# A change to a kernel

A Trainium2 kernel in Tile for eight cores. Each change is traced through the code before it is run; then its result is given, and at the end why.

## The inputs

From the reference program:

~~~python
kernel_name = 'mk_seq_postln_d1_jaxref_r8_63142f'
~~~

The reference program's inputs, by name, type and shape, before any split over the cores:

~~~text
L0_attn_x: bfloat16 [16, 512, 128]
L0_attn_Wq: bfloat16 [128, 128]
L0_attn_bq: bfloat16 [128]
L0_attn_Wk: bfloat16 [128, 128]
L0_attn_bk: bfloat16 [128]
L0_attn_Wv: bfloat16 [128, 128]
L0_attn_bv: bfloat16 [128]
L0_attn_Wo: bfloat16 [128, 128]
L0_attn_bo: bfloat16 [128]
L0_ffn_Wg: bfloat16 [128, 8]
L0_ffn_We: bfloat16 [8, 128, 128]
L0_ffn_be: bfloat16 [8, 128]
~~~

## The kernel

This version passes the check below.

~~~python
import numpy as np
import ml_dtypes
from contextlib import ExitStack
import concourse.bass as bass
from concourse import mybir
BF = mybir.dt.bfloat16
F32 = mybir.dt.float32
AF = mybir.ActivationFunctionType
OP = mybir.AluOpType
AX = mybir.AxisListType
ET = mybir.EngineType
bf16 = ml_dtypes.bfloat16
def input_shard_spec():
    return {"L0_attn_x": (("core_a", "core_b", "hbm"), None, None)}
def _consts():
    c = {}
    I = np.eye(128, dtype=np.float32)
    R = np.zeros((128, 128), np.float32)
    for h in range(16):
        for d in range(8):
            if d < 4:
                R[h * 8 + d + 4, h * 8 + d] = -1.0
            else:
                R[h * 8 + d - 4, h * 8 + d] = 1.0
    C = I - 1.0 / 128
    row0 = np.zeros((128, 128), np.float32)
    row0[0] = 1.0
    c["mats"] = np.concatenate([I, R], 1).astype(bf16)
    c["mats2"] = np.concatenate([C, np.zeros((128, 8)), np.full((128, 1), 1 / 128, np.float32), row0], 1).astype(bf16)
    theta = 1250.0 ** (-2.0 * np.arange(4) / 8)
    pos = np.arange(1, 513)
    ang = theta[:, None].astype(np.float32) * pos[None, :].astype(np.float32)
    cos = np.tile(np.cos(ang), (32, 1))
    sin = np.tile(np.sin(ang), (32, 1))
    s = 1 / np.sqrt(8.0)
    cs = np.stack([cos * s, sin * s, cos, sin], 1).astype(bf16)
    c["cs"] = np.stack([cs[:, :, :256], cs[:, :, 256:]], 0)
    km = np.zeros((128, 16), np.float32)
    for p in range(128):
        km[p, p // 8] = 1
    c["km"] = km
    return c
def kernel(tc, ins, outs):
    nc = tc.nc
    K = _consts()
    x, out = ins["L0_attn_x"], outs[0]
    d_mats = nc.inline_tensor(K["mats"], name="c_mats")
    d_mats2 = nc.inline_tensor(K["mats2"], name="c_mats2")
    d_cs = nc.inline_tensor(K["cs"], name="c_cs")
    d_km = nc.inline_tensor(K["km"], name="c_km")
    W = {k: ins["L0_attn_" + k] for k in ("Wq", "Wk", "Wv", "Wo", "bq", "bk", "bv", "bo")}
    with ExitStack() as es:
        cp = es.enter_context(tc.sbuf_pool(name="const", bufs=1))
        wk = es.enter_context(tc.sbuf_pool(name="work", bufs=2))
        sm = es.enter_context(tc.sbuf_pool(name="small", bufs=2))
        pp = es.enter_context(tc.sbuf_pool(name="ptiles", bufs=22))
        U = [(0, 0, (0, 1)), (0, 1, (0, 1)), (1, 0, (0, 1)), (1, 1, (0,)), (1, 1, (1,))]
        ps_s = es.enter_context(tc.psum_pool(name="ps_s", bufs=2))
        ps_o = es.enter_context(tc.psum_pool(name="ps_o", bufs=1))
        ps_m = es.enter_context(tc.psum_pool(name="ps_m", bufs=3))
        mats = cp.tile([128, 256], BF, name="mats")
        ident, rotm = mats[:, 0:128], mats[:, 128:256]
        M = cp.tile([128, 265], BF, name="M")
        cen, row0 = M[:, 0:128], M[:, 137:265]
        xs = [cp.tile([128, 2, 128], BF, name=f"xs{u}") for u in range(4)]
        w_sb = {k: cp.tile([128, 128], BF, name="w" + k) for k in ("Wq", "Wk", "Wv", "Wo")}
        cs = [cp.tile([128, 4, 256], BF, name=f"cs{i}") for i in range(2)]
        km = cp.tile([128, 16], F32, name="km")
        we = cp.tile([128, 8, 128], BF, name="we")
        bcol = {k: cp.tile([128, 1], BF, name="c" + k) for k in ("bq", "bk", "bv", "bo")}
        beS = cp.tile([128, 2, 128], BF, name="beS")
        def ldx(eng, u):
            eng.dma_start(out=xs[u][:], in_=x[u // 2, (u % 2) * 256:(u % 2) * 256 + 256].rearrange("(t p) d -> p t d", p=128))
        def ldb(eng, k):
            eng.dma_start(out=bcol[k][:], in_=W[k].rearrange("(p o) -> p o", o=1))
        nc.sync.dma_start(out=mats[:], in_=d_mats[:, :])
        nc.scalar.dma_start(out=w_sb["Wq"][:], in_=W["Wq"][:, :])
        ldx(nc.sync, 0)
        nc.scalar.dma_start(out=w_sb["Wk"][:], in_=W["Wk"][:, :])
        ldb(nc.sync, "bq")
        ldb(nc.scalar, "bk")
        nc.scalar.preload_act_table_set("natural_log_exp_and_others")
        nc.sync.dma_start(out=cs[0][:], in_=d_cs[0])
        nc.sync.dma_start(out=km[:], in_=d_km[:, :])
        nc.sync.dma_start(out=w_sb["Wv"][:], in_=W["Wv"][:, :])
        ldx(nc.sync, 1)
        nc.sync.dma_start(out=cs[1][:], in_=d_cs[1])
        ldx(nc.sync, 2)
        ldx(nc.sync, 3)
        nc.sync.dma_start(out=M[:], in_=d_mats2[:, :])
        nc.sync.dma_start(out=M[:, 128:136], in_=ins["L0_ffn_Wg"][:, :])
        nc.sync.dma_start(out=w_sb["Wo"][:], in_=W["Wo"][:, :])
        ldb(nc.sync, "bv")
        ldb(nc.sync, "bo")
        va = [cp.tile([128, 2, 16, 9], BF, name=f"va{u}") for u in range(4)]
        kM = [cp.tile([128, 16, 256], BF, name=f"kM{u}") for u in range(4)]
        onesm = cp.tile([128, 512], BF, name="onesm")
        nc.vector.memset(onesm[:], 1.0)
        nc.gpsimd.memset(va[0][:], 1.0)
        nc.gpsimd.memzero(kM[2][:])
        nc.gpsimd.memset(va[2][:], 1.0)
        nc.gpsimd.memset(va[1][:], 1.0)
        nc.gpsimd.memzero(kM[1][:])
        nc.gpsimd.memset(va[3][:], 1.0)
        nc.gpsimd.memzero(kM[3][:])
        nc.gpsimd.dma_start(out=we[:], in_=ins["L0_ffn_We"].rearrange("e d h -> d e h"))
        nc.gpsimd.memzero(beS[:])
        for i in range(2):
            nc.gpsimd.dma_start(out=beS[8 * i:8 * i + 8, i, :], in_=ins["L0_ffn_be"][:, :])
        epsc = cp.tile([128, 2], F32, name="epsc")
        nc.vector.memset(epsc[:, 0:1], 1e-5)
        nc.vector.memset(epsc[:, 1:2], 1e-10)
        dpad = [cp.tile([128, 128], BF, name=f"dpad{i}") for i in range(2)]
        for t in dpad:
            nc.gpsimd.memzero(t[:])
        brow = cp.tile([128, 138], BF, name="brow")
        nc.gpsimd.memzero(brow[:])
        wqT = cp.tile([128, 256], BF, name="wqT")
        wkT = cp.tile([128, 256], BF, name="wkT")
        wvT = cp.tile([128, 128], BF, name="wvT")
        woM = cp.tile([128, 138], BF, name="woM")
        brot = cp.tile([128, 2], F32, name="brot")
        bres = cp.tile([128, 1], F32, name="bres")
        csg = cp.tile([128, 8], F32, name="csg")
        xT = [cp.tile([128, 256], BF, name=f"xT{u}") for u in range(4)]
        qT = [cp.tile([128, 256], BF, name=f"qT{u}") for u in range(4)]
        oT = [cp.tile([128, 128 * len(u[2])], BF, name=f"oT{i}") for i, u in enumerate(U)]
        res = [cp.tile([128, len(u[2]), 128], BF, name=f"res{i}") for i, u in enumerate(U)]
        every = [cp.tile([128, 8, 128 * len(u[2])], BF, name=f"every{i}") for i, u in enumerate(U)]
        def mt(shape, dt=F32, nm="m"):
            return ps_m.tile(shape, dt, name=nm, tag="m")
        def wprep(k, dst, n, act):
            p = mt([128, 512])
            nc.tensor.matmul(p[:, :n], w_sb[k][:], mats[:, :n], start=True, stop=True)
            if act:
                nc.scalar.copy(dst[:], p[:, :n])
            else:
                nc.vector.tensor_copy(out=dst[:], in_=p[:, :n])
        def prep_late():
            p = mt([128, 512])
            nc.tensor.matmul(p[:, :137], w_sb["Wo"][:], M[:, :137], start=True, stop=True)
            nc.tensor.matmul(p[:, 256:264], onesm[:, :128], M[:, 128:136], start=True, stop=True)
            nc.vector.tensor_copy(out=woM[:, :137], in_=p[:, :137])
            nc.vector.tensor_copy(out=csg[:], in_=p[:, 256:264])
            yield
            yield
            p = mt([128, 512])
            nc.tensor.matmul(p[:1, :137], bcol["bo"][:], M[:, :137], start=True, stop=False)
            nc.tensor.matmul(p[:1, :137], bcol["bv"][:], woM[:, :137], start=False, stop=True)
            nc.vector.tensor_copy(out=brow[:1, :137], in_=p[:1, :137])
            p = mt([128, 512])
            nc.tensor.matmul(p[:, :1], cen, bcol["bo"][:], start=True, stop=False)
            nc.tensor.matmul(p[:, :1], woM[:, 0:128], bcol["bv"][:], start=False, stop=True)
            nc.vector.tensor_copy(out=bres[:], in_=p[:, :1])
            yield
        def xpose(w, act=False):
            p = mt([128, 2, 128], BF, "mt")
            for i in range(2):
                nc.tensor.transpose(p[:, i], xs[w][:, i], ident)
            nc.vector.tensor_copy(out=xT[w][:], in_=p[:].rearrange("a b c -> a (b c)"))
        def rope_mm(w, src):
            p = mt([128, 2, 256])
            for r in range(2):
                nc.tensor.matmul(p[:, r], src[:, r * 128:(r + 1) * 128], xT[w][:], start=True, stop=True)
            return p
        def rope_dve(w, p, dst, bk, bi, ci):
            t = wk.tile([128, 2, 256], BF, name="ropet")
            for r in range(2):
                bias = bcol[bk][:] if r == 0 else brot[:, bi:bi + 1]
                nc.vector.scalar_tensor_tensor(t[:, r], p[:, r], bias, cs[w % 2][:, ci + r], op0=OP.add, op1=OP.mult)
            nc.vector.tensor_add(dst, t[:, 0], t[:, 1])
        def vproj(w):
            p = mt([128, 2, 128])
            for kb in range(2):
                nc.tensor.matmul(p[:, kb], xT[w][:, kb * 128:(kb + 1) * 128], wvT[:], start=True, stop=True)
            nc.vector.tensor_copy(out=va[w][:, :, :, 0:8], in_=p[:].rearrange("p k (h d) -> p k h d", d=8))
        def proj_q(w):
            xpose(w)
            yield
            rope_dve(w, rope_mm(w, wqT), qT[w][:], "bq", 0, 0)
            yield
        def proj_k(w):
            kk = wk.tile([128, 256], BF, name="kk")
            rope_dve(w, rope_mm(w, wkT), kk[:], "bk", 1, 2)
            for h in range(16):
                nc.sync.dma_start(out=kM[w][8 * h:8 * h + 8, h], in_=kk[8 * h:8 * h + 8, :])
            yield
            vproj(w)
            yield
        def ffn(u, tail=False):
            b, H, qts = U[u]
            nt = len(qts)
            w = b * 2 + H
            o0 = qts[0] * 128
            xTu, oTu = xT[w][:, o0:o0 + 128 * nt], oT[u][:]
            p = mt([128, 512])
            nc.tensor.matmul(p[:, :128 * nt], cen, xTu, start=True, stop=False)
            nc.tensor.matmul(p[:, :128 * nt], woM[:, 0:128], oTu, start=False, stop=True)
            rcT = wk.tile([128, 256], BF, name="rcT")
            nc.vector.tensor_scalar(rcT[:, :128 * nt], p[:, :128 * nt], bres[:], None, op0=OP.add)
            rcv = rcT[:, :128 * nt].rearrange("d (p i) -> d i p", i=nt)
            xv = xTu.rearrange("d (p i) -> d i p", i=nt)
            ov = oTu.rearrange("d (p i) -> d i p", i=nt)
            yield
            r = mt([128, nt, 256])
            for i in range(nt):
                nc.tensor.matmul(r[:, i, :137], row0, brow[:, :137], start=True, stop=False)
                nc.tensor.matmul(r[:, i, :137], xv[:, i], M[:, :137], start=False, stop=False)
                nc.tensor.matmul(r[:, i, :137], ov[:, i], woM[:, :137], start=False, stop=True)
            B = [128, nt, 8]
            lg = sm.tile([128, 2, 8], F32, name="lg")[:, :nt]
            mean = sm.tile([128, 2], F32, name="mean")[:, :nt]
            st = sm.tile([128, 2, 6], F32, name="st")[:, :nt]
            mv = sm.tile([128, 2, 2], F32, name="mv")[:, :nt]
            for i in range(nt):
                nc.vector.bn_stats(st[:, i], r[:, i, 0:128])
            nc.vector.tensor_copy(out=mean, in_=r[:, :, 136])
            for i in range(nt):
                nc.vector.bn_aggr(mv[:, i], st[:, i])
            nc.vector.tensor_tensor(lg, csg[:].unsqueeze(1).to_broadcast(B), mean.unsqueeze(2).to_broadcast(B), op=OP.mult)
            nc.vector.tensor_tensor(lg, r[:, :, 128:136], lg, op=OP.subtract)
            yield
            lnv = sm.tile([128, 2], F32, name="lnv")[:, :nt]
            rstd = sm.tile([128, 2], F32, name="rstd")[:, :nt]
            std = sm.tile([128, 2], F32, name="std")[:, :nt]
            nc.scalar.activation(lnv, mv[:, :, 1], AF.Ln, bias=epsc[:, 0:1])
            nc.scalar.activation(rstd, lnv, AF.Exp, scale=-0.5)
            nc.scalar.activation(std, lnv, AF.Exp, scale=0.5)
            top = sm.tile([128, 2, 8], F32, name="top")[:, :nt]
            for i in range(nt):
                nc.vector.max(top[:, i], lg[:, i])
            e = sm.tile([128, 2, 8], F32, name="e")[:, :nt]
            for i in range(nt):
                nc.vector.tensor_scalar(e[:, i], lg[:, i], top[:, i, 0:1], rstd[:, i:i + 1], op0=OP.subtract, op1=OP.mult)
            yield
            ee = sm.tile([128, 2, 8], F32, name="ee")[:, :nt]
            nc.scalar.activation(ee, e, AF.Exp)
            em = sm.tile([128, 2, 8], F32, name="em")[:, :nt]
            den = sm.tile([128, 2], F32, name="den")[:, :nt]
            for i in range(nt):
                nc.vector.scalar_tensor_tensor(em[:, i], lg[:, i], top[:, i, 1:2], ee[:, i], op0=OP.is_ge, op1=OP.mult)
            nc.vector.reduce_sum(den, em, axis=AX.X)
            rden = sm.tile([128, 2], F32, name="rden")[:, :nt]
            nc.vector.reciprocal(rden, den)
            disp = sm.tile([128, 2, 8], F32, name="disp")[:, :nt]
            nc.vector.tensor_tensor(disp, em, rden.unsqueeze(2).to_broadcast(B), op=OP.mult)
            dp = dpad[u % 2]
            nc.vector.tensor_tensor(dp[:, 0:8 * nt].rearrange("p (a b) -> p a b", b=8), disp, std.unsqueeze(2).to_broadcast(B), op=OP.mult)
            yield
            prod = wk.tile([128, 2, 8, 128], BF, name="prod")
            for i in range(nt):
                for eh in range(2):
                    p = mt([128, 4, 128])
                    nc.tensor.matmul(p[:], rcv[:, i], we[:, eh * 4:eh * 4 + 4], start=True, stop=True)
                    if tail and eh == 1:
                        for k in range(4):
                            nc.scalar.activation(prod[:, i, eh * 4 + k], p[:, k], AF.Copy, scale=disp[:, i, eh * 4 + k:eh * 4 + k + 1])
                    else:
                        nc.vector.tensor_tensor(prod[:, i, eh * 4:eh * 4 + 4], p[:],
                                                disp[:, i, eh * 4:eh * 4 + 4].unsqueeze(2).to_broadcast([128, 4, 128]), op=OP.mult)
                    if eh == 0 and i == nt - 1:
                        p = mt([128, 128], BF, "mt")
                        nc.tensor.transpose(p[:], dp[:], ident)
                        dT = sm.tile([128, 128], BF, name="dT")
                        nc.vector.tensor_copy(out=dT[:], in_=p[:])
                    yield
            acc = mt([128, nt, 128])
            for i in range(nt):
                nc.tensor.matmul(acc[:, i], rcv[:, i], ident, start=True, stop=False)
                nc.tensor.matmul(acc[:, i], dT[:], beS[:, i], start=False, stop=False)
                for ex in range(8):
                    nc.tensor.matmul(acc[:, i], ident, prod[:, i, ex], start=False, stop=(ex == 7))
                if i < nt - 1:
                    yield
            st2 = sm.tile([128, 2, 6], F32, name="st2")[:, :nt]
            mv2 = sm.tile([128, 2, 2], F32, name="mv2")[:, :nt]
            for i in range(nt):
                nc.vector.bn_stats(st2[:, i], acc[:, i])
            for i in range(nt):
                nc.vector.bn_aggr(mv2[:, i], st2[:, i])
            vv = sm.tile([128, 2], F32, name="vv")[:, :nt]
            nc.vector.scalar_tensor_tensor(vv, mv[:, :, 1], 1e-5, mv2[:, :, 1], op0=OP.mult, op1=OP.add)
            yield
            nc.scalar.activation(vv, vv, AF.Ln, bias=epsc[:, 1:2])
            rstd2 = sm.tile([128, 2], F32, name="rstd2")[:, :nt]
            nc.scalar.activation(rstd2, vv, AF.Exp, scale=-0.5)
            for i in range(nt):
                nc.vector.tensor_scalar(res[u][:, i], acc[:, i], mv2[:, i, 0:1], rstd2[:, i:i + 1], op0=OP.subtract, op1=OP.mult)
            with tc.collective(replica_groups=[list(range(8))], shared_outs=[every[u][:]], sems=1) as cc:
                (recv,) = cc.sems
                inc = cc.remote_dma_broadcast_einops(every[u][:], res[u][:].rearrange("p i d -> p (i d)"), remote_sem=recv, repeat="R p f -> S p R f")
                cc.wait_inc(recv, inc, acquire=[every[u][:]])
            if nt == 2:
                ovw = out.rearrange("(r c) (h p i) d -> c h p r (i d)", c=2, h=2, i=2)[b, H]
            else:
                ovw = out.rearrange("(r c) (t p) d -> c t p r d", c=2, p=128)[b, 2 * H + qts[0]]
            nc.sync.dma_start(out=ovw, in_=every[u][:])
            yield
        def mk(u, heads, kb):
            b, H, qts = U[u]
            qs = [q for q in qts if 2 * H + q >= kb]
            w = 128 * len(qs)
            n = 1024 // w
            return [(u, [(h, kb, i * w, w) for i, h in enumerate(heads[g:g + n])]) for g in range(0, len(heads), n)]
        lo, hi = list(range(8)), list(range(8, 16))
        S = []
        for hd in (lo, hi):
            S += mk(0, hd, 0) + mk(0, hd, 1)
        S += mk(1, lo, 0) + mk(1, lo, 1)
        for hd in (lo, hi):
            S += mk(2, hd, 0) + mk(2, hd, 1)
        S += mk(1, lo, 3) + mk(1, lo, 2)
        S += mk(1, hi, 0) + mk(1, hi, 1) + mk(1, hi, 3) + mk(1, hi, 2)
        for hd in (lo, hi):
            S += mk(3, hd, 2) + mk(3, hd, 0) + mk(3, hd, 1)
        for hd in (lo, hi):
            S += mk(4, hd, 3) + mk(4, hd, 0) + mk(4, hd, 1) + mk(4, hd, 2)
        pts = {}
        blk = {}
        po_t = {}
        done_g = set()
        cnt_u = {u: 16 * len(U[u][2]) for u in range(len(U))}
        def emit_scores(n):
            u, s = S[n]
            b, H, qts = U[u]
            sc = ps_s.tile([128, 1024], F32, name="sc")
            q1 = (qts[-1] + 1) * 128
            for h, kb, c0, w in s:
                nc.tensor.matmul(sc[:, c0:c0 + w], kM[b * 2 + kb // 2][:, h, (kb % 2) * 128:(kb % 2) * 128 + 128],
                                 qT[b * 2 + H][:, q1 - w:q1], start=True, stop=True)
            return sc
        def emit_exp(n, sc):
            u, s = S[n]
            b, H, qts = U[u]
            pt = pp.tile([128, 1024], BF, name="pt")
            nc.scalar.activation(pt[:], sc[:], AF.Exp)
            pts[n] = pt
            kb, w = s[0][1], s[0][3]
            q0 = qts[-1] + 1 - w // 128
            for h, _, c0, _ in s:
                for j in range(w // 128):
                    blk[(u, q0 + j, h, kb)] = (n, c0 + 128 * j)
            if 2 * H + q0 == kb:
                v = pt[:].rearrange("p (c x) -> p c x", x=w)[:, :, 0:128]
                nc.gpsimd.affine_select(out=v, in_=v, pattern=[[0, 1024 // w], [1, 128]], compare_op=OP.is_ge,
                                        fill=0.0, base=0, channel_multiplier=-1)
            out_g = []
            for h, _, _, _ in s:
                for q in qts:
                    if (u, q, h) not in done_g and all((u, q, h, k) in blk for k in range(2 * H + q + 1)):
                        done_g.add((u, q, h))
                        out_g.append((u, q, h))
            return out_g
        def emit_pv(g):
            u, q, h = g
            b, H, qts = U[u]
            if u not in po_t:
                po_t[u] = ps_o.tile([128, len(qts), 16, 9], F32, name="po")
            po = po_t[u]
            kbs = sorted(range(2 * H + q + 1), key=lambda k: blk[(u, q, h, k)][0])
            for j, kb in enumerate(kbs):
                n, c0 = blk[(u, q, h, kb)]
                nc.tensor.matmul(po[:, q - qts[0], h, :], pts[n][:, c0:c0 + 128], va[b * 2 + kb // 2][:, kb % 2, h, :],
                                 start=(j == 0), stop=(j == len(kbs) - 1))
            cnt_u[u] -= 1
            if cnt_u[u] == 0:
                f = finish_unit(u)
                next(f)
                bg.append(f)
                bg.append(ffn(u, tail=(u == len(U) - 1)))
            return len(kbs)
        def finish_unit(u):
            nt = len(U[u][2])
            po = po_t[u]
            rs = sm.tile([128, 2, 16], F32, name="rs")[:, :nt]
            nc.vector.reciprocal(rs, po[:, :, :, 8])
            on = wk.tile([128, 2, 16, 8], BF, name="on")[:, :nt]
            nc.vector.tensor_tensor(on, po[:, :, :, 0:8], rs.unsqueeze(3).to_broadcast([128, nt, 16, 8]), op=OP.mult)
            yield
            p = mt([128, 2, 128], BF, "mt")
            for i in range(nt):
                nc.tensor.transpose(p[:, i], on[:, i].rearrange("p h d -> p (h d)"), ident)
            nc.vector.tensor_copy(out=oT[u][:], in_=p[:, :nt].rearrange("a b c -> a (b c)"))
            yield
        from collections import deque
        bg = deque()
        def pump(k):
            while k > 0 and bg:
                try:
                    next(bg[0])
                    k -= 1
                except StopIteration:
                    bg.popleft()
        with tc.manual_schedule(engines={ET.PE, ET.Activation, ET.DVE}):
            p = mt([128, 512])
            for _ in range(5):
                nc.tensor.matmul(p[:], onesm[:, :128], onesm[:], start=True, stop=True)
            wprep("Wq", wqT, 256, True)
            xpose(0)
            wprep("Wk", wkT, 256, True)
            p = mt([128, 512])
            nc.tensor.matmul(p[:, 0:1], rotm, bcol["bq"][:], start=True, stop=True)
            nc.tensor.matmul(p[:, 1:2], rotm, bcol["bk"][:], start=True, stop=True)
            nc.vector.tensor_copy(out=brot[:], in_=p[:, :2])
            pq = rope_mm(0, wqT)
            pk = rope_mm(0, wkT)
            tq = wk.tile([128, 2, 256], BF, name="tq")
            for r in range(2):
                bias = bcol["bq"][:] if r == 0 else brot[:, 0:1]
                nc.scalar.activation(tq[:, r], pq[:, r], AF.Identity, bias=bias)
            kk0 = wk.tile([128, 256], BF, name="kk")
            rope_dve(0, pk, kk0[:], "bk", 1, 2)
            nc.vector.tensor_tensor(tq[:], tq[:], cs[0][:, 0:2], op=OP.mult)
            nc.vector.tensor_add(qT[0][:], tq[:, 0], tq[:, 1])
            def mask0(h, act=False):
                if act:
                    nc.scalar.activation(kM[0][:, h], kk0[:], AF.Copy, scale=km[:, h:h + 1])
                else:
                    nc.vector.tensor_scalar(kM[0][:, h], kk0[:], km[:, h:h + 1], None, op0=OP.mult)
            mask0(0)
            mask0(2, True)
            mask0(1)
            mask0(3, True)
            sc = emit_scores(0)
            for h in (4, 5, 6, 7):
                mask0(h)
            wprep("Wv", wvT, 128, False)
            sc1 = emit_scores(1)
            vproj(0)
            for h in range(8, 16):
                mask0(h)
            gens = {("q", w): proj_q(w) for w in (1, 2, 3)}
            gens.update({("k", w): proj_k(w) for w in (1, 2, 3)})
            for key in (("q", 1), ("q", 2), ("k", 2), ("k", 1)):
                bg.append(gens[key])
            bg.append(prep_late())
            bg.append(gens[("q", 3)])
            bg.append(gens[("k", 3)])
            def require(n):
                u, s = S[n]
                b, H, qts = U[u]
                need = {("q", b * 2 + H)} | {("k", b * 2 + e[1] // 2) for e in s}
                for key in need:
                    while key in gens and gens[key] in bg:
                        pump(1)
            N = len(S)
            pvq = deque()
            scs = {0: sc, 1: sc1}
            for n in range(N):
                new = emit_exp(n, scs.pop(n))
                if n + 1 < N and n + 1 not in scs:
                    require(n + 1)
                    scs[n + 1] = emit_scores(n + 1)
                cnt = 0
                while pvq and pvq[0][0] <= n - 1 and cnt < 12:
                    cnt += emit_pv(pvq.popleft()[1])
                for g in new:
                    pvq.append((n, g))
                pump(1)
            while pvq:
                emit_pv(pvq.popleft()[1])
            pump(10000)
~~~

## The check

Each version is built for the chip and then run in the instruction-level simulator with its race detector on. The run must end, and the outputs must be finite and agree with the reference within bounds. A version can fail by a data race, a semaphore race, a deadlock, NaN or inf, wrong values, a read of memory that it has not written, or a refusal by the build. The simulator fills memory that was never written with NaN and refuses most reads of bytes that still belong to an earlier tile. Tile gives a tile its slot at its first write; tiles of one tag take their slots in the order in which the code first writes them, while other ready work may be reordered; a deadlock over slots is found when the kernel is built.

## Change 1, to the kernel above

~~~diff
--- before.py
+++ after.py
@@ -1,5 +1,6 @@
 import numpy as np
 import ml_dtypes
+from collections import deque
 from contextlib import ExitStack
 import concourse.bass as bass
 from concourse import mybir
@@ -35,9 +36,9 @@
     s = 1 / np.sqrt(8.0)
     cs = np.stack([cos * s, sin * s, cos, sin], 1).astype(bf16)
     c["cs"] = np.stack([cs[:, :, :256], cs[:, :, 256:]], 0)
-    km = np.zeros((128, 16), np.float32)
+    km = np.zeros((128, 4), np.float32)
     for p in range(128):
-        km[p, p // 8] = 1
+        km[p, (p // 8) % 4] = 1
     c["km"] = km
     return c
 def kernel(tc, ins, outs):
@@ -53,11 +54,12 @@
         cp = es.enter_context(tc.sbuf_pool(name="const", bufs=1))
         wk = es.enter_context(tc.sbuf_pool(name="work", bufs=2))
         sm = es.enter_context(tc.sbuf_pool(name="small", bufs=2))
-        pp = es.enter_context(tc.sbuf_pool(name="ptiles", bufs=22))
+        pp = es.enter_context(tc.sbuf_pool(name="ptiles", bufs=14))
+        M_BUFS = 3
         U = [(0, 0, (0, 1)), (0, 1, (0, 1)), (1, 0, (0, 1)), (1, 1, (0,)), (1, 1, (1,))]
         ps_s = es.enter_context(tc.psum_pool(name="ps_s", bufs=2))
         ps_o = es.enter_context(tc.psum_pool(name="ps_o", bufs=1))
-        ps_m = es.enter_context(tc.psum_pool(name="ps_m", bufs=3))
+        ps_m = es.enter_context(tc.psum_pool(name="ps_m", bufs=M_BUFS))
         mats = cp.tile([128, 256], BF, name="mats")
         ident, rotm = mats[:, 0:128], mats[:, 128:256]
         M = cp.tile([128, 265], BF, name="M")
@@ -65,7 +67,7 @@
         xs = [cp.tile([128, 2, 128], BF, name=f"xs{u}") for u in range(4)]
         w_sb = {k: cp.tile([128, 128], BF, name="w" + k) for k in ("Wq", "Wk", "Wv", "Wo")}
         cs = [cp.tile([128, 4, 256], BF, name=f"cs{i}") for i in range(2)]
-        km = cp.tile([128, 16], F32, name="km")
+        km = cp.tile([128, 4], F32, name="km")
         we = cp.tile([128, 8, 128], BF, name="we")
         bcol = {k: cp.tile([128, 1], BF, name="c" + k) for k in ("bq", "bk", "bv", "bo")}
         beS = cp.tile([128, 2, 128], BF, name="beS")
@@ -93,16 +95,13 @@
         ldb(nc.sync, "bv")
         ldb(nc.sync, "bo")
         va = [cp.tile([128, 2, 16, 9], BF, name=f"va{u}") for u in range(4)]
-        kM = [cp.tile([128, 16, 256], BF, name=f"kM{u}") for u in range(4)]
+        kM = [cp.tile([128, 4, 256], BF, name=f"kM{u}") for u in range(4)]
         onesm = cp.tile([128, 512], BF, name="onesm")
         nc.vector.memset(onesm[:], 1.0)
         nc.gpsimd.memset(va[0][:], 1.0)
-        nc.gpsimd.memzero(kM[2][:])
         nc.gpsimd.memset(va[2][:], 1.0)
         nc.gpsimd.memset(va[1][:], 1.0)
-        nc.gpsimd.memzero(kM[1][:])
         nc.gpsimd.memset(va[3][:], 1.0)
-        nc.gpsimd.memzero(kM[3][:])
         nc.gpsimd.dma_start(out=we[:], in_=ins["L0_ffn_We"].rearrange("e d h -> d e h"))
         nc.gpsimd.memzero(beS[:])
         for i in range(2):
@@ -127,87 +126,133 @@
         oT = [cp.tile([128, 128 * len(u[2])], BF, name=f"oT{i}") for i, u in enumerate(U)]
         res = [cp.tile([128, len(u[2]), 128], BF, name=f"res{i}") for i, u in enumerate(U)]
         every = [cp.tile([128, 8, 128 * len(u[2])], BF, name=f"every{i}") for i, u in enumerate(U)]
+        m_live = []
+        def m_free():
+            return len(m_live) < M_BUFS or not m_live[len(m_live) - M_BUFS]
         def mt(shape, dt=F32, nm="m"):
-            return ps_m.tile(shape, dt, name=nm, tag="m")
+            assert m_free()
+            m_live.append(True)
+            return len(m_live) - 1, ps_m.tile(shape, dt, name=nm, tag="m")
+        def mfree(ix):
+            m_live[ix] = False
+        def slots(k=1):
+            while any(len(m_live) + i >= M_BUFS and m_live[len(m_live) + i - M_BUFS] for i in range(k)):
+                yield
         def wprep(k, dst, n, act):
-            p = mt([128, 512])
+            ix, p = mt([128, 512])
             nc.tensor.matmul(p[:, :n], w_sb[k][:], mats[:, :n], start=True, stop=True)
             if act:
                 nc.scalar.copy(dst[:], p[:, :n])
             else:
                 nc.vector.tensor_copy(out=dst[:], in_=p[:, :n])
+            mfree(ix)
         def prep_late():
-            p = mt([128, 512])
+            yield from slots()
+            ix, p = mt([128, 512])
             nc.tensor.matmul(p[:, :137], w_sb["Wo"][:], M[:, :137], start=True, stop=True)
             nc.tensor.matmul(p[:, 256:264], onesm[:, :128], M[:, 128:136], start=True, stop=True)
+            yield
             nc.vector.tensor_copy(out=woM[:, :137], in_=p[:, :137])
             nc.vector.tensor_copy(out=csg[:], in_=p[:, 256:264])
-            yield
-            yield
-            p = mt([128, 512])
+            mfree(ix)
+            yield
+            yield from slots()
+            ix, p = mt([128, 512])
             nc.tensor.matmul(p[:1, :137], bcol["bo"][:], M[:, :137], start=True, stop=False)
             nc.tensor.matmul(p[:1, :137], bcol["bv"][:], woM[:, :137], start=False, stop=True)
+            nc.tensor.matmul(p[:, 256:257], cen, bcol["bo"][:], start=True, stop=False)
+            nc.tensor.matmul(p[:, 256:257], woM[:, 0:128], bcol["bv"][:], start=False, stop=True)
+            yield
             nc.vector.tensor_copy(out=brow[:1, :137], in_=p[:1, :137])
-            p = mt([128, 512])
-            nc.tensor.matmul(p[:, :1], cen, bcol["bo"][:], start=True, stop=False)
-            nc.tensor.matmul(p[:, :1], woM[:, 0:128], bcol["bv"][:], start=False, stop=True)
-            nc.vector.tensor_copy(out=bres[:], in_=p[:, :1])
-            yield
-        def xpose(w, act=False):
-            p = mt([128, 2, 128], BF, "mt")
+            nc.vector.tensor_copy(out=bres[:], in_=p[:, 256:257])
+            mfree(ix)
+        def xpose_pe(w):
+            ix, p = mt([128, 2, 128], BF, "mt")
             for i in range(2):
                 nc.tensor.transpose(p[:, i], xs[w][:, i], ident)
+            return ix, p
+        def xpose_dve(w, ixp):
+            ix, p = ixp
             nc.vector.tensor_copy(out=xT[w][:], in_=p[:].rearrange("a b c -> a (b c)"))
+            mfree(ix)
         def rope_mm(w, src):
-            p = mt([128, 2, 256])
+            ix, p = mt([128, 2, 256])
             for r in range(2):
                 nc.tensor.matmul(p[:, r], src[:, r * 128:(r + 1) * 128], xT[w][:], start=True, stop=True)
-            return p
-        def rope_dve(w, p, dst, bk, bi, ci):
+            return ix, p
+        def rope_dve(w, ixp, dst, bk, bi, ci):
+            ix, p = ixp
             t = wk.tile([128, 2, 256], BF, name="ropet")
             for r in range(2):
                 bias = bcol[bk][:] if r == 0 else brot[:, bi:bi + 1]
                 nc.vector.scalar_tensor_tensor(t[:, r], p[:, r], bias, cs[w % 2][:, ci + r], op0=OP.add, op1=OP.mult)
             nc.vector.tensor_add(dst, t[:, 0], t[:, 1])
-        def vproj(w):
-            p = mt([128, 2, 128])
+            mfree(ix)
+        def masks(w, kk):
+            for j in range(4):
+                nc.vector.tensor_scalar(kM[w][:, j], kk[:], km[:, j:j + 1], None, op0=OP.mult)
+        def v_pe(w):
+            ix, p = mt([128, 2, 128])
             for kb in range(2):
                 nc.tensor.matmul(p[:, kb], xT[w][:, kb * 128:(kb + 1) * 128], wvT[:], start=True, stop=True)
+            return ix, p
+        def v_dve(w, ixp):
+            ix, p = ixp
             nc.vector.tensor_copy(out=va[w][:, :, :, 0:8], in_=p[:].rearrange("p k (h d) -> p k h d", d=8))
-        def proj_q(w):
-            xpose(w)
-            yield
-            rope_dve(w, rope_mm(w, wqT), qT[w][:], "bq", 0, 0)
-            yield
-        def proj_k(w):
+            mfree(ix)
+        def proj(w):
+            yield from slots()
+            a = xpose_pe(w)
+            yield
+            xpose_dve(w, a)
+            yield
+            yield from slots(2)
+            pq = rope_mm(w, wqT)
+            pk = rope_mm(w, wkT)
+            yield
+            rope_dve(w, pq, qT[w][:], "bq", 0, 0)
             kk = wk.tile([128, 256], BF, name="kk")
-            rope_dve(w, rope_mm(w, wkT), kk[:], "bk", 1, 2)
-            for h in range(16):
-                nc.sync.dma_start(out=kM[w][8 * h:8 * h + 8, h], in_=kk[8 * h:8 * h + 8, :])
-            yield
-            vproj(w)
-            yield
-        def ffn(u, tail=False):
+            rope_dve(w, pk, kk[:], "bk", 1, 2)
+            yield
+            yield from slots()
+            a = v_pe(w)
+            masks(w, kk)
+            yield
+            v_dve(w, a)
+        def post(u, tail=False):
             b, H, qts = U[u]
             nt = len(qts)
             w = b * 2 + H
             o0 = qts[0] * 128
+            B = [128, nt, 8]
+            po = po_t[u]
+            rs = sm.tile([128, 2, 16], F32, name="rs")[:, :nt]
+            nc.vector.reciprocal(rs, po[:, :, :, 8])
+            on = wk.tile([128, 2, 16, 8], BF, name="on")[:, :nt]
+            nc.vector.tensor_tensor(on, po[:, :, :, 0:8], rs.unsqueeze(3).to_broadcast([128, nt, 16, 8]), op=OP.mult)
+            po_free.append(u)
+            yield
+            yield from slots()
+            ix, p = mt([128, 2, 128], BF, "mt")
+            for i in range(nt):
+                nc.tensor.transpose(p[:, i], on[:, i].rearrange("p h d -> p (h d)"), ident)
+            yield
+            nc.vector.tensor_copy(out=oT[u][:], in_=p[:, :nt].rearrange("a b c -> a (b c)"))
+            mfree(ix)
+            yield
             xTu, oTu = xT[w][:, o0:o0 + 128 * nt], oT[u][:]
-            p = mt([128, 512])
-            nc.tensor.matmul(p[:, :128 * nt], cen, xTu, start=True, stop=False)
-            nc.tensor.matmul(p[:, :128 * nt], woM[:, 0:128], oTu, start=False, stop=True)
-            rcT = wk.tile([128, 256], BF, name="rcT")
-            nc.vector.tensor_scalar(rcT[:, :128 * nt], p[:, :128 * nt], bres[:], None, op0=OP.add)
-            rcv = rcT[:, :128 * nt].rearrange("d (p i) -> d i p", i=nt)
             xv = xTu.rearrange("d (p i) -> d i p", i=nt)
             ov = oTu.rearrange("d (p i) -> d i p", i=nt)
-            yield
-            r = mt([128, nt, 256])
+            yield from slots(2)
+            ir, r = mt([128, nt, 256])
             for i in range(nt):
                 nc.tensor.matmul(r[:, i, :137], row0, brow[:, :137], start=True, stop=False)
                 nc.tensor.matmul(r[:, i, :137], xv[:, i], M[:, :137], start=False, stop=False)
                 nc.tensor.matmul(r[:, i, :137], ov[:, i], woM[:, :137], start=False, stop=True)
-            B = [128, nt, 8]
+            ix, p = mt([128, 512])
+            nc.tensor.matmul(p[:, :128 * nt], cen, xTu, start=True, stop=False)
+            nc.tensor.matmul(p[:, :128 * nt], woM[:, 0:128], oTu, start=False, stop=True)
+            yield
             lg = sm.tile([128, 2, 8], F32, name="lg")[:, :nt]
             mean = sm.tile([128, 2], F32, name="mean")[:, :nt]
             st = sm.tile([128, 2, 6], F32, name="st")[:, :nt]
@@ -219,6 +264,15 @@
                 nc.vector.bn_aggr(mv[:, i], st[:, i])
             nc.vector.tensor_tensor(lg, csg[:].unsqueeze(1).to_broadcast(B), mean.unsqueeze(2).to_broadcast(B), op=OP.mult)
             nc.vector.tensor_tensor(lg, r[:, :, 128:136], lg, op=OP.subtract)
+            mfree(ir)
+            top = sm.tile([128, 2, 8], F32, name="top")[:, :nt]
+            rcT = wk.tile([128, 256], BF, name="rcT")
+            nc.vector.tensor_scalar(rcT[:, :128 * nt], p[:, :128 * nt], bres[:], None, op0=OP.add)
+            mfree(ix)
+            for i in range(nt):
+                nc.vector.max(top[:, i], lg[:, i])
+            rcv = rcT[:, :128 * nt].rearrange("d (p i) -> d i p", i=nt)
+            yield
             yield
             lnv = sm.tile([128, 2], F32, name="lnv")[:, :nt]
             rstd = sm.tile([128, 2], F32, name="rstd")[:, :nt]
@@ -226,15 +280,14 @@
             nc.scalar.activation(lnv, mv[:, :, 1], AF.Ln, bias=epsc[:, 0:1])
             nc.scalar.activation(rstd, lnv, AF.Exp, scale=-0.5)
             nc.scalar.activation(std, lnv, AF.Exp, scale=0.5)
-            top = sm.tile([128, 2, 8], F32, name="top")[:, :nt]
-            for i in range(nt):
-                nc.vector.max(top[:, i], lg[:, i])
+            yield
             e = sm.tile([128, 2, 8], F32, name="e")[:, :nt]
             for i in range(nt):
                 nc.vector.tensor_scalar(e[:, i], lg[:, i], top[:, i, 0:1], rstd[:, i:i + 1], op0=OP.subtract, op1=OP.mult)
             yield
             ee = sm.tile([128, 2, 8], F32, name="ee")[:, :nt]
             nc.scalar.activation(ee, e, AF.Exp)
+            yield
             em = sm.tile([128, 2, 8], F32, name="em")[:, :nt]
             den = sm.tile([128, 2], F32, name="den")[:, :nt]
             for i in range(nt):
@@ -246,25 +299,39 @@
             nc.vector.tensor_tensor(disp, em, rden.unsqueeze(2).to_broadcast(B), op=OP.mult)
             dp = dpad[u % 2]
             nc.vector.tensor_tensor(dp[:, 0:8 * nt].rearrange("p (a b) -> p a b", b=8), disp, std.unsqueeze(2).to_broadcast(B), op=OP.mult)
-            yield
             prod = wk.tile([128, 2, 8, 128], BF, name="prod")
+            dT = sm.tile([128, 128], BF, name="dT")
+            pend = []
+            def dve_prod():
+                ix, p, i, eh = pend.pop(0)
+                if eh < 0:
+                    nc.vector.tensor_copy(out=dT[:], in_=p[:])
+                elif tail and eh == 1:
+                    for k in range(4):
+                        nc.scalar.activation(prod[:, i, eh * 4 + k], p[:, k], AF.Copy, scale=disp[:, i, eh * 4 + k:eh * 4 + k + 1])
+                else:
+                    nc.vector.tensor_tensor(prod[:, i, eh * 4:eh * 4 + 4], p[:],
+                                            disp[:, i, eh * 4:eh * 4 + 4].unsqueeze(2).to_broadcast([128, 4, 128]), op=OP.mult)
+                mfree(ix)
             for i in range(nt):
                 for eh in range(2):
-                    p = mt([128, 4, 128])
+                    if pend:
+                        dve_prod()
+                    yield from slots()
+                    ix, p = mt([128, 4, 128])
                     nc.tensor.matmul(p[:], rcv[:, i], we[:, eh * 4:eh * 4 + 4], start=True, stop=True)
-                    if tail and eh == 1:
-                        for k in range(4):
-                            nc.scalar.activation(prod[:, i, eh * 4 + k], p[:, k], AF.Copy, scale=disp[:, i, eh * 4 + k:eh * 4 + k + 1])
-                    else:
-                        nc.vector.tensor_tensor(prod[:, i, eh * 4:eh * 4 + 4], p[:],
-                                                disp[:, i, eh * 4:eh * 4 + 4].unsqueeze(2).to_broadcast([128, 4, 128]), op=OP.mult)
-                    if eh == 0 and i == nt - 1:
-                        p = mt([128, 128], BF, "mt")
-                        nc.tensor.transpose(p[:], dp[:], ident)
-                        dT = sm.tile([128, 128], BF, name="dT")
-                        nc.vector.tensor_copy(out=dT[:], in_=p[:])
+                    pend.append((ix, p, i, eh))
                     yield
-            acc = mt([128, nt, 128])
+            dve_prod()
+            yield from slots()
+            ix, p = mt([128, 128], BF, "mt")
+            nc.tensor.transpose(p[:], dp[:], ident)
+            pend.append((ix, p, 0, -1))
+            yield
+            dve_prod()
+            yield
+            yield from slots()
+            ix, acc = mt([128, nt, 128])
             for i in range(nt):
                 nc.tensor.matmul(acc[:, i], rcv[:, i], ident, start=True, stop=False)
                 nc.tensor.matmul(acc[:, i], dT[:], beS[:, i], start=False, stop=False)
@@ -272,6 +339,7 @@
                     nc.tensor.matmul(acc[:, i], ident, prod[:, i, ex], start=False, stop=(ex == 7))
                 if i < nt - 1:
                     yield
+            yield
             st2 = sm.tile([128, 2, 6], F32, name="st2")[:, :nt]
             mv2 = sm.tile([128, 2, 2], F32, name="mv2")[:, :nt]
             for i in range(nt):
@@ -281,11 +349,14 @@
             vv = sm.tile([128, 2], F32, name="vv")[:, :nt]
             nc.vector.scalar_tensor_tensor(vv, mv[:, :, 1], 1e-5, mv2[:, :, 1], op0=OP.mult, op1=OP.add)
             yield
+            yield
             nc.scalar.activation(vv, vv, AF.Ln, bias=epsc[:, 1:2])
             rstd2 = sm.tile([128, 2], F32, name="rstd2")[:, :nt]
             nc.scalar.activation(rstd2, vv, AF.Exp, scale=-0.5)
+            yield
             for i in range(nt):
                 nc.vector.tensor_scalar(res[u][:, i], acc[:, i], mv2[:, i, 0:1], rstd2[:, i:i + 1], op0=OP.subtract, op1=OP.mult)
+            mfree(ix)
             with tc.collective(replica_groups=[list(range(8))], shared_outs=[every[u][:]], sems=1) as cc:
                 (recv,) = cc.sems
                 inc = cc.remote_dma_broadcast_einops(every[u][:], res[u][:].rearrange("p i d -> p (i d)"), remote_sem=recv, repeat="R p f -> S p R f")
@@ -295,26 +366,19 @@
             else:
                 ovw = out.rearrange("(r c) (t p) d -> c t p r d", c=2, p=128)[b, 2 * H + qts[0]]
             nc.sync.dma_start(out=ovw, in_=every[u][:])
-            yield
-        def mk(u, heads, kb):
+        def mk(u, js, kb):
             b, H, qts = U[u]
             qs = [q for q in qts if 2 * H + q >= kb]
             w = 128 * len(qs)
+            heads = [4 * g + j for j in js for g in range(4)]
             n = 1024 // w
             return [(u, [(h, kb, i * w, w) for i, h in enumerate(heads[g:g + n])]) for g in range(0, len(heads), n)]
-        lo, hi = list(range(8)), list(range(8, 16))
+        lo, hi = (0, 1), (2, 3)
         S = []
-        for hd in (lo, hi):
-            S += mk(0, hd, 0) + mk(0, hd, 1)
-        S += mk(1, lo, 0) + mk(1, lo, 1)
-        for hd in (lo, hi):
-            S += mk(2, hd, 0) + mk(2, hd, 1)
-        S += mk(1, lo, 3) + mk(1, lo, 2)
-        S += mk(1, hi, 0) + mk(1, hi, 1) + mk(1, hi, 3) + mk(1, hi, 2)
-        for hd in (lo, hi):
-            S += mk(3, hd, 2) + mk(3, hd, 0) + mk(3, hd, 1)
-        for hd in (lo, hi):
-            S += mk(4, hd, 3) + mk(4, hd, 0) + mk(4, hd, 1) + mk(4, hd, 2)
+        for u, kbs in ((0, (0, 1)), (2, (0, 1)), (1, (2, 3, 0, 1)), (3, (2, 0, 1)), (4, (3, 0, 1, 2))):
+            for js in (lo, hi):
+                for kb in kbs:
+                    S += mk(u, js, kb)
         pts = {}
         blk = {}
         po_t = {}
@@ -326,8 +390,9 @@
             sc = ps_s.tile([128, 1024], F32, name="sc")
             q1 = (qts[-1] + 1) * 128
             for h, kb, c0, w in s:
-                nc.tensor.matmul(sc[:, c0:c0 + w], kM[b * 2 + kb // 2][:, h, (kb % 2) * 128:(kb % 2) * 128 + 128],
-                                 qT[b * 2 + H][:, q1 - w:q1], start=True, stop=True)
+                g = slice(32 * (h // 4), 32 * (h // 4) + 32)
+                nc.tensor.matmul(sc[:, c0:c0 + w], kM[b * 2 + kb // 2][g, h % 4, (kb % 2) * 128:(kb % 2) * 128 + 128],
+                                 qT[b * 2 + H][g, q1 - w:q1], start=True, stop=True)
             return sc
         def emit_exp(n, sc):
             u, s = S[n]
@@ -364,99 +429,84 @@
                                  start=(j == 0), stop=(j == len(kbs) - 1))
             cnt_u[u] -= 1
             if cnt_u[u] == 0:
-                f = finish_unit(u)
-                next(f)
-                bg.append(f)
-                bg.append(ffn(u, tail=(u == len(U) - 1)))
+                gens.append(post(u, tail=(u == len(U) - 1)))
             return len(kbs)
-        def finish_unit(u):
-            nt = len(U[u][2])
-            po = po_t[u]
-            rs = sm.tile([128, 2, 16], F32, name="rs")[:, :nt]
-            nc.vector.reciprocal(rs, po[:, :, :, 8])
-            on = wk.tile([128, 2, 16, 8], BF, name="on")[:, :nt]
-            nc.vector.tensor_tensor(on, po[:, :, :, 0:8], rs.unsqueeze(3).to_broadcast([128, nt, 16, 8]), op=OP.mult)
-            yield
-            p = mt([128, 2, 128], BF, "mt")
-            for i in range(nt):
-                nc.tensor.transpose(p[:, i], on[:, i].rearrange("p h d -> p (h d)"), ident)
-            nc.vector.tensor_copy(out=oT[u][:], in_=p[:, :nt].rearrange("a b c -> a (b c)"))
-            yield
-        from collections import deque
-        bg = deque()
-        def pump(k):
-            while k > 0 and bg:
+        po_free = []
+        gens = []
+        def advance():
+            for g in list(gens):
                 try:
-                    next(bg[0])
-                    k -= 1
+                    next(g)
                 except StopIteration:
-                    bg.popleft()
+                    gens.remove(g)
         with tc.manual_schedule(engines={ET.PE, ET.Activation, ET.DVE}):
-            p = mt([128, 512])
+            ix, p = mt([128, 512])
             for _ in range(5):
                 nc.tensor.matmul(p[:], onesm[:, :128], onesm[:], start=True, stop=True)
+            mfree(ix)
             wprep("Wq", wqT, 256, True)
-            xpose(0)
+            a = xpose_pe(0)
+            xpose_dve(0, a)
             wprep("Wk", wkT, 256, True)
-            p = mt([128, 512])
+            ix, p = mt([128, 512])
             nc.tensor.matmul(p[:, 0:1], rotm, bcol["bq"][:], start=True, stop=True)
             nc.tensor.matmul(p[:, 1:2], rotm, bcol["bk"][:], start=True, stop=True)
             nc.vector.tensor_copy(out=brot[:], in_=p[:, :2])
-            pq = rope_mm(0, wqT)
+            mfree(ix)
+            iq, pq = rope_mm(0, wqT)
             pk = rope_mm(0, wkT)
             tq = wk.tile([128, 2, 256], BF, name="tq")
             for r in range(2):
                 bias = bcol["bq"][:] if r == 0 else brot[:, 0:1]
                 nc.scalar.activation(tq[:, r], pq[:, r], AF.Identity, bias=bias)
+            mfree(iq)
             kk0 = wk.tile([128, 256], BF, name="kk")
             rope_dve(0, pk, kk0[:], "bk", 1, 2)
             nc.vector.tensor_tensor(tq[:], tq[:], cs[0][:, 0:2], op=OP.mult)
             nc.vector.tensor_add(qT[0][:], tq[:, 0], tq[:, 1])
-            def mask0(h, act=False):
-                if act:
-                    nc.scalar.activation(kM[0][:, h], kk0[:], AF.Copy, scale=km[:, h:h + 1])
-                else:
-                    nc.vector.tensor_scalar(kM[0][:, h], kk0[:], km[:, h:h + 1], None, op0=OP.mult)
-            mask0(0)
-            mask0(2, True)
-            mask0(1)
-            mask0(3, True)
-            sc = emit_scores(0)
-            for h in (4, 5, 6, 7):
-                mask0(h)
+            nc.vector.tensor_scalar(kM[0][:, 0], kk0[:], km[:, 0:1], None, op0=OP.mult)
+            scs = {0: emit_scores(0)}
+            for j in (1, 2, 3):
+                nc.vector.tensor_scalar(kM[0][:, j], kk0[:], km[:, j:j + 1], None, op0=OP.mult)
             wprep("Wv", wvT, 128, False)
-            sc1 = emit_scores(1)
-            vproj(0)
-            for h in range(8, 16):
-                mask0(h)
-            gens = {("q", w): proj_q(w) for w in (1, 2, 3)}
-            gens.update({("k", w): proj_k(w) for w in (1, 2, 3)})
-            for key in (("q", 1), ("q", 2), ("k", 2), ("k", 1)):
-                bg.append(gens[key])
-            bg.append(prep_late())
-            bg.append(gens[("q", 3)])
-            bg.append(gens[("k", 3)])
+            scs[1] = emit_scores(1)
+            v_dve(0, v_pe(0))
+            pg = {w: proj(w) for w in (2, 1, 3)}
+            gens.append(pg[2])
+            starts = {3: pg[1], 6: pg[3], 9: prep_late()}
             def require(n):
                 u, s = S[n]
                 b, H, qts = U[u]
-                need = {("q", b * 2 + H)} | {("k", b * 2 + e[1] // 2) for e in s}
-                for key in need:
-                    while key in gens and gens[key] in bg:
-                        pump(1)
+                for w in {b * 2 + H} | {b * 2 + e[1] // 2 for e in s}:
+                    while w in pg and (pg[w] in gens or pg[w] in starts.values()):
+                        if pg[w] not in gens:
+                            gens.append(pg[w])
+                            for k in [k for k, v in starts.items() if v is pg[w]]:
+                                del starts[k]
+                        advance()
             N = len(S)
             pvq = deque()
-            scs = {0: sc, 1: sc1}
+            last_u = None
             for n in range(N):
                 new = emit_exp(n, scs.pop(n))
                 if n + 1 < N and n + 1 not in scs:
                     require(n + 1)
                     scs[n + 1] = emit_scores(n + 1)
+                advance()
+                if n in starts:
+                    gens.append(starts.pop(n))
                 cnt = 0
-                while pvq and pvq[0][0] <= n - 1 and cnt < 12:
+                while pvq and pvq[0][0] <= n - 1 and cnt < 14:
+                    u = pvq[0][1][0]
+                    if u not in po_t and po_t and len(po_free) < len(po_t):
+                        break
                     cnt += emit_pv(pvq.popleft()[1])
                 for g in new:
                     pvq.append((n, g))
-                pump(1)
-            while pvq:
-                emit_pv(pvq.popleft()[1])
-            pump(10000)
+            while pvq or gens:
+                while pvq:
+                    u = pvq[0][1][0]
+                    if u not in po_t and po_t and len(po_free) < len(po_t):
+                        break
+                    emit_pv(pvq.popleft()[1])
+                advance()
~~~

### Trace

1. The diff in order.
- `km` becomes [128,4] with `(p // 8) % 4`. `ptiles` goes from 22 to 14 bufs, and `M_BUFS = 3` is named.
- `kM` shrinks to [128,4,256], and its memzeros and the per-head DMAs are removed.
- `mt` counts its live tiles of tag "m" in `m_live`; `slots` makes a generator yield until the ring of 3 is free.
- `prep_late` is split into stages, with `bres` now in columns 256:257 of the tile that holds `brow`.
- `proj` replaces `proj_q`/`proj_k`; `post` replaces `finish_unit`/`ffn`.
- `mk` takes heads `4*g+j`, and S is reordered.
- `emit_scores` contracts over 32 partitions.
- One FIFO `bg` becomes the list `gens`; each `advance()` steps every generator once. `starts = {3: pg[1], 6: pg[3], 9: prep_late()}`.

2. Is `kM` fully written without the memzeros? `nc.vector.tensor_scalar(kM[w][:, j], kk[:], km[:, j:j + 1], ...)` covers all 128 partitions for j = 0..3. In quadrant g, column j keeps partitions with (p//8)%4 = j, which is head 4g+j. Scores read `[g, h % 4]` with g = 32*(h//4), and 4*(h//4)+h%4 = h. The values are right and every byte is written.

3. Score banks. The first tile has heads 0,4,8,12 with w = 256. Heads 0 and 4 (row groups 0 and 32) write columns 0:512, one bank; heads 8 and 12 write the other. The Trainium skill's PSUM page says different row tiles may not access one bank at the same time and that software must order them. Nothing separates these neighbouring matmuls. This is a real hazard on the chip; whether the simulator flags two writes of one in-order engine is not shown. It stays open as a rival.

4. Trip counts. For u0, kb 0 has two q blocks (w = 256, two tiles per four-by-two heads) and kb 1 has only q 1 (w = 128, one tile). So u0 has tiles 0..5, u2 has 6..11, u1 has 12..25, u3 has 26..31, u4 has 32..39.

5. When does `post(0)` enter `gens`? Tile 5 completes eight q1 groups of 2 matmuls each. At n=6, `cnt < 14` allows 7 groups. The eighth is emitted at n=7, `cnt_u[0]` reaches 0, and `gens.append(post(...))` runs. The next queued groups belong to u2 and break on `po_free`.
`prep_late` is appended at n=9, after that trip's `advance()`. It therefore stands behind `post(0)` in the list.

6. Do the ring stalls hold `post(0)` back long enough? The prologue uses indices 0..8, all freed.
- n=0: proj 2 takes 9. n=2: it takes 10,11, freed n=3. n=4: it takes 12, and proj 1 takes 13.
- n=5: `require(6)` advances once, freeing 12 and 13; the ordinary advance gives proj 1 14,15.
- n=6: frees 14,15; proj 3 appended. n=7: proj 1 takes 16, proj 3 takes 17.
- n=8: 16 and 17 freed; post emits `rs`/`on`.
- n=9: proj 3 takes 18,19; post takes 20 for its transposes. `prep_late` is appended.
- n=10: 18,19 freed; post copies `oT`, frees 20; prep takes 21.
- n=11: proj 3 takes 22; post needs two slots, index 21 is still live, so it yields once; prep then copies `woM` and `csg` and frees 21.
- n=12: 22 freed; post takes 23,24 and emits its matmuls; prep takes 25 and emits the `brow`/`bres` matmuls.
- n=13: post goes first and emits its statistics and `rcT`; prep then emits its copies.
One stall occurs, and `woM` and `csg` are just in time.

7. The reads at n=12 and n=13. At n=12 post emits `nc.tensor.matmul(r[:, i, :137], row0, brow[:, :137], ...)`. `brow` holds only the earlier `memzero`, so the bias row is missing there.
At n=13 post emits `nc.vector.tensor_scalar(rcT[:, :128 * nt], p[:, :128 * nt], bres[:], None, op0=OP.add)`. The only writer of `bres` is `nc.vector.tensor_copy(out=bres[:], in_=p[:, 256:257])` in `prep_late`, emitted later in the same `advance()`.
Could some other write cover it? `bres = cp.tile([128, 1], F32, name="bres")` has no memset. Could the scheduler swap the two? Both are on DVE inside `manual_schedule`, which keeps the written order, and dependencies follow that order, so the copy would be a later writer and not the source. Extra advances from `require` move both generators together and cannot change their order. The read meets bytes nobody wrote.

8. In the old code `prep_late` stood in the FIFO `bg` ahead of every `finish_unit` and `ffn`, so that ordering is what the removal took away. A generator list stepped in parallel has no replacement: `post` never checks that prep has ended.

9. Remaining places. `kk` has 2 bufs in the order kk0, w2, w1, w3; w2's masks are emitted at n=4, before w3's `kk` at n=10, so this closes. `rope_mm(w, ...)` has its two slots reserved by `slots(2)`. The extra `bres` group in the same bank as `brow` starts after the first group has ended and uses other columns, so its `first_mm` harms nothing.
Late posts: `mv` has 2 bufs and `post(4)` would reuse u1's slot. Without stalls u1's `vv` comes at advance 46 and u4's `mv` at 44, both on DVE in order. A slot cycle is plausible there, though the acc tile's ring stalls shift both counts, so it is not proved.

10. Weighing. The read of `bres` is fixed by emission order and follows on every schedule; it is in the first post and precedes any late slot cycle in the code. The row-group bank overlap comes earlier in time but depends on what the detector models, and the `mv` cycle on stall counts. The forecast is a read of `bres` before any write of it, with a deadlock and a bank conflict as rivals.

Verdict before the run: it reads memory that it has not written, or goes out of bounds (chance of passing: 4 in 100).

### Result

The version deadlocked.

~~~text
concourse.bass_interp.DeadlockException: Deadlock detected!
Tile mv_1419 (needed by I-1422, InstBNStatsAggregate from kernel.py::264) is waiting for a slot of tag 'mv' (without tag= or offset=, a tile's tag is its name) of pool 'small' (bufs=2); all of that tag's slots are held by mv_1153, mv_1364.
Tile m_1450 (needed by I-1451, InstMatmult from kernel.py::322) is waiting for a slot of tag 'm' (without tag= or offset=, a tile's tag is its name) of pool 'ps_m' (bufs=3); all of that tag's slots are held by m_1396, m_1400, m_1403.
If the tiles on a line above must be live at the same time, raise bufs= for their tag or give some of them another tag.
Core 0, ins I-1423, InstTensorTensor from kernel.py::265 deadlocked waiting for instruction I-1422, InstBNStatsAggregate from kernel.py::264 to start in instruction I-1423
Core 0, ins I-1424, InstTensorTensor from kernel.py::266 deadlocked waiting for instruction I-1423, InstTensorTensor from kernel.py::265 to complete in instruction I-1424
Core 0, ins I-1427, InstTensorScalarPtr from kernel.py::270 deadlocked waiting for instruction I-1424, InstTensorTensor from kernel.py::266 to start in instruction I-1427
Core 0, ins I-1428, InstMax from kernel.py::273 deadlocked waiting for instruction I-1424, InstTensorTensor from kernel.py::266 to complete in instruction I-1428
Core 0, ins I-1428, InstMax from kernel.py::273 deadlocked waiting for instruction I-1427, InstTensorScalarPtr from kernel.py::270 to start in instruction I-1428
Core 0, ins I-1441, InstTensorScalarPtr from kernel.py::294 deadlocked waiting for instruction I-1428, InstMax from kernel.py::273 to start in instruction I-1441
Core 0, ins I-1442, InstTensorReduce from kernel.py::295 deadlocked waiting for instruction I-1441, InstTensorScalarPtr from kernel.py::294 to complete in instruction I-1442
Core 0, ins I-1444, InstReciprocal from kernel.py::297 deadlocked waiting for instruction I-1442, InstTensorReduce from kernel.py::295 to complete in instruction I-1444
[cut]
~~~

## Trying a fix

Step 9 found it: the third post's `mv_1419` wants a slot held by `mv_1153` and `mv_1364`, blocking DVE and hence `m_1450`. At most two bodies may be open. Step 7's unwritten `bres` and the bias row missing from `brow`, and successive units sharing `dpad[u % 2]`, need ordering too.

~~~diff
--- before.py
+++ after.py
@@ -166,4 +166,5 @@
             nc.vector.tensor_copy(out=brow[:1, :137], in_=p[:1, :137])
             nc.vector.tensor_copy(out=bres[:], in_=p[:, 256:257])
+            ended.append(-1)
             mfree(ix)
         def xpose_pe(w):
@@ -231,4 +232,5 @@
             on = wk.tile([128, 2, 16, 8], BF, name="on")[:, :nt]
             nc.vector.tensor_tensor(on, po[:, :, :, 0:8], rs.unsqueeze(3).to_broadcast([128, nt, 16, 8]), op=OP.mult)
+            seq = len(po_free)
             po_free.append(u)
             yield
@@ -241,4 +243,6 @@
             mfree(ix)
             yield
+            while -1 not in ended or (seq > 1 and po_free[seq - 2] not in ended):
+                yield
             xTu, oTu = xT[w][:, o0:o0 + 128 * nt], oT[u][:]
             xv = xTu.rearrange("d (p i) -> d i p", i=nt)
@@ -298,5 +302,5 @@
             disp = sm.tile([128, 2, 8], F32, name="disp")[:, :nt]
             nc.vector.tensor_tensor(disp, em, rden.unsqueeze(2).to_broadcast(B), op=OP.mult)
-            dp = dpad[u % 2]
+            dp = dpad[seq % 2]
             nc.vector.tensor_tensor(dp[:, 0:8 * nt].rearrange("p (a b) -> p a b", b=8), disp, std.unsqueeze(2).to_broadcast(B), op=OP.mult)
             prod = wk.tile([128, 2, 8, 128], BF, name="prod")
@@ -367,4 +371,5 @@
                 ovw = out.rearrange("(r c) (t p) d -> c t p r d", c=2, p=128)[b, 2 * H + qts[0]]
             nc.sync.dma_start(out=ovw, in_=every[u][:])
+            ended.append(u)
         def mk(u, js, kb):
             b, H, qts = U[u]
@@ -433,4 +438,5 @@
             return len(kbs)
         po_free = []
+        ended = []
         gens = []
         def advance():
~~~

Each body waits until `prep_late` has emitted `bres` and until the body two before it has ended, so every two-buffer tag has its old uses emitted first, and `dpad` alternates by order. Waiting generators hold no `m` tile and have already released `po`, so no new cycle appears. The remaining risk is a fault the deadlock hid, above all the row-group score matmuls that share a bank. Chance of passing: 80 in 100.

The patched version failed with a data race.

~~~text
concourse.bass_interp.WorkerRaceCondition: Worker process crashed during simulation: 1 (exit code 1), 2 (exit code 1), 3 (exit code 1), 4 (exit code 1), 5 (exit code 1), 6 (exit code 1), 7 (exit code 1), 8 (exit code 1)
Worker 1 raised bass_rust.PsumBankConflict: PSUM bank conflict (core 0): PE WRITE(sc_249) and the earlier PE WRITE(sc_249) both use PSUM bank 0, partitions 0-31, and nothing orders them: the earlier instruction is PE instruction #32 and engine PE is only synchronized with PE instructions through #30. PSUM collision: two Tensor Engine matmuls from different row tiles (stationary operands at SBUF partitions 0 and 32, tiling mode 32x128) write the same PSUM bank quadrant (partitions 0-127 and 0-127) without ordering. The PE array runs different row tiles of one tiling mode concurrently; on trn2 t [cut]
[cut]
~~~

### A second try, on top of the first

The first try's deadlock is gone, and the simulator now shows the fault it hid, step 3's rival. The message names two PE writes of `sc_249` in bank 0, with stationary operands at partitions 0 and 32 and no order between them. `mk` orders heads by `j` and then `g`. For w = 256, heads 0 and 4 fill columns 0:512 and heads 8 and 12 the other bank; for w = 128, four row tiles share each bank. The change's head order, with its 32-partition slices, brought this in. A bank must hold one row tile only. Listing whole groups gives that: a w = 256 tile holds one group, and a w = 128 tile holds two, one per bank. `scs[0]` then reads all four columns of `kM[0]`, so the masks must come before it.

~~~diff
--- before.py
+++ after.py
@@ -376,5 +376,5 @@
             qs = [q for q in qts if 2 * H + q >= kb]
             w = 128 * len(qs)
-            heads = [4 * g + j for j in js for g in range(4)]
+            heads = [4 * g + j for g in js for j in range(4)]
             n = 1024 // w
             return [(u, [(h, kb, i * w, w) for i, h in enumerate(heads[g:g + n])]) for g in range(0, len(heads), n)]
@@ -472,7 +472,7 @@
             nc.vector.tensor_add(qT[0][:], tq[:, 0], tq[:, 1])
             nc.vector.tensor_scalar(kM[0][:, 0], kk0[:], km[:, 0:1], None, op0=OP.mult)
-            scs = {0: emit_scores(0)}
             for j in (1, 2, 3):
                 nc.vector.tensor_scalar(kM[0][:, j], kk0[:], km[:, j:j + 1], None, op0=OP.mult)
+            scs = {0: emit_scores(0)}
             wprep("Wv", wvT, 128, False)
             scs[1] = emit_scores(1)
~~~

Four w = 128 blocks or two w = 256 blocks fill a bank, and all now come from one row group. A reused `sc` slot waits for the exponential that read its earlier matmuls, so row tiles of successive tiles are ordered too. Tile counts, group sizes and slot lifetimes stay as before. A later race or value fault that the early stop hid remains the risk. Chance of passing: 86 in 100.

The patched version passed the check.

The run confirms that both shown faults are gone; it was not run on a chip. The patch cures both. It gives up a third overlapping body and the mix of row groups within a w = 256 tile. The `bres` and `dpad` hunks were never tested alone. "the third post's `mv_1419`" holds only for the third body open at once: `I-1422` is followed at once by `I-1423`, so that unit has one aggregate and `nt` of 1, while the third post in order, u1's, has two. By step 9's counts it is `post(4)`, with the slots held by u1 and u3. "every two-buffer tag" is too wide: `rs` and `on` are written before the wait. "A bank must hold one row tile only" is too strict: ordered writes may share one.

## Why change 1 failed

Each tag whose first write and last read are on one manually ordered engine needs as many slots as it has units between the two. `manual_schedule` keeps DVE in written order, so a write cannot wait for a read written after it; the `m_live` guard covers only tag "m". Before the change, `next(bg[0])` ran one `ffn` to its end. The second rule: different row tiles of one tiling mode may not write one PSUM bank quadrant unordered. Full 128-partition score matmuls had avoided that.

On a chip. The build stops while the instructions are being ordered, so no program exists and nothing reaches a chip.

The trace in hindsight. Step 10 went wrong. It put the `bres` read first because it "precedes any late slot cycle in the code". The check states that a slot deadlock is found when the kernel is built, before the simulator executes any read, so position in the code could not rank the two.

Step 9 had the right tag and the counts 46 and 44, then set them aside because "the acc tile's ring stalls shift both counts". It never traced those stalls, though a stall of u1 only delays its `vv`. To save the order, u4 would have had to slip by at least two advances more than u1. Step 8 saw that the FIFO was gone, yet applied this only to `prep_late`.

Step 3's bank overlap was a true fault, hidden by the deadlock; the first try's run showed it and the patched version regroups the heads. The `bres` read was never shown by a run. The patched version closes it with `ended.append(-1)` and the wait in `post`.

To carry over. When a change turns background stages that ran one at a time into interleaved generators on manually ordered engines, compare, for every tag, the number of units between first write and last read with `bufs`. Rank a slot cycle above any run-time fault, since by the stated check it stops the build.
